# A change to a kernel

A Trainium2 kernel in raw Bass. Each change is traced through the code before it is run; then its result is given, and at the end why.

## The inputs

From the reference program:

~~~python
kernel_name = 'mk_decoder_preln_d2_seqx_r4_310a38'
~~~

The reference program's inputs, by name, type and shape:

~~~text
x: float32 [2, 1024, 256]
ctx_1024: float32 [2, 154, 256]
mask_SxS2_bk0: bool [1024, 154]
L0_attn_norm_g: float32 [256]
L0_attn_norm_b: float32 [256]
L0_attn_qw: float32 [256, 256]
L0_attn_kw: float32 [256, 256]
L0_attn_vw: float32 [256, 256]
L0_attn_ow: float32 [256, 256]
L0_attn_ob: float32 [256]
L0_attn_ffn_norm_g: float32 [256]
L0_attn_ffn_norm_b: float32 [256]
L0_attn_w1: float32 [512, 256]
L0_attn_b1: float32 [512]
L0_attn_w2: float32 [256, 512]
L0_attn_b2: float32 [256]
L0_xattn_w_q: float32 [256, 256]
L0_xattn_w_k: float32 [256, 256]
L0_xattn_w_v: float32 [256, 256]
L0_xattn_w_o: float32 [256, 256]
L0_ffn_rhs: float32 [256, 256]
L1_attn_Wq: float32 [256, 256]
L1_attn_Wk: float32 [256, 256]
L1_attn_Wv: float32 [256, 512]
L1_attn_Wg: float32 [256, 512]
L1_attn_gk_w1: float32 [256, 16]
L1_attn_gk_w2: float32 [16, 256]
L1_attn_gk_b: float32 [256]
L1_attn_Wo: float32 [512, 256]
L1_attn_rms_w: float32 [128]
L1_xattn_wq: float32 [256, 256]
L1_xattn_wk: float32 [256, 256]
L1_xattn_wv: float32 [256, 256]
L1_xattn_wo: float32 [256, 256]
L1_ffn_w1: float32 [1024, 256]
L1_ffn_conv_w: float32 [1024, 1, 3]
L1_ffn_conv_b: float32 [1024]
L1_ffn_w2: float32 [256, 1024]
~~~

## The kernel

This version passes the check below. Parts that the changes do not touch are left out, as marked.

~~~python
from contextlib import ExitStack
import math
import numpy as np
import concourse.bass as bass
from concourse import mybir
F32 = mybir.dt.float32
BF16 = mybir.dt.bfloat16
U8 = mybir.dt.uint8
ALU = mybir.AluOpType
ACT = mybir.ActivationFunctionType
AXX = mybir.AxisListType.X
P = 128
B, T, D = 2, 1024, 256
N = B * T
NT = N // P
BLK = 512
NB = N // BLK
SUB = BLK // P
KD = D // P
# ... lines 20 to 22 left out
PAIR = 2 * CTX
# ... lines 24 to 26 left out
LR = 16
FH = 1024
NC = FH // P
EPS = 1e-5
# ... lines 31 to 36 stand in the diff
    g = np.exp(np.linspace(math.log(1 / 32), math.log(1 / 512), H).astype(np.float32)).astype(np.float32)
    return (np.float32(1.0) - g).astype(np.float64)
def constants():
    c = {}
# ... lines 41 to 43 left out
    c["ident"] = np.eye(P)
    c["group_mean"] = (p[:, None] // 16 == p[None, :] // 16) / 16.0
    c["parity"] = np.stack([(p // DH) % 2 == 0, (p // DH) % 2 == 1], 1)
    even = (dim_head % 2 == 0)
    c["col_parity"] = np.broadcast_to(np.stack([even, ~even]).reshape(1, 2 * D), (P, 2 * D))
# ... lines 49 to 55 left out
    c["decay"] = dm.reshape(P, -1)
    c["k_decay"] = g[dim_head][None, :] ** (P - 1 - p)[:, None]
    qd = np.stack([g[dim_head[kk * P:(kk + 1) * P]][:, None] ** (p + 1)[None, :] for kk in range(2)], 1)
    c["q_decay"] = (qd / math.sqrt(DH)).reshape(P, -1)
# ... lines 60 to 68 left out
    at = 0
# ... lines 70 to 85 left out
class Chain:
    def __init__(self, eng, sem):
        self.eng, self.sem, self.base, self.n, self.off = eng, sem, 0, 0, 0
    def begin(self, i, per):
        self.per, self.n, self.off = per, 0, i * per
# ... lines 91 to 94 left out
    def end(self, trips=1):
        assert self.n == self.per, (self.n, self.per)
        self.base += self.per * trips
        self.n, self.off = 0, 0
# ... lines 99 to 113 left out
def normalise(nc, R, dve, i, xn, last_sem):
    for s in range(SUB):
        ins = nc.vector.tensor_scalar(
            xn[:, s * D:(s + 1) * D], R.x[:, tokens(i, s)],
            R.mv[:, bass.ds(i * (2 * SUB) + 2 * s, 1)], R.rstd[:, bass.ds(i * SUB + s, 1)],
            ALU.subtract, ALU.mult)
    ins.then_inc(last_sem, 1)
def turn(nc, ps, xn, ident, last_sem, bank0=0):
    for k in range(KD):
        for s in range(SUB):
            ins = nc.tensor.transpose(ps[:, bank0 + k, s * P:(s + 1) * P],
                                      xn[:, s * D + k * P:s * D + (k + 1) * P], ident)
    ins.then_inc(last_sem, 1)
def carried(eng, sem):
    eng.sem_inc(sem, 1)
def block_stats(nc, R, chain, carrier, i):
    carried(chain.eng, carrier)
    for s in range(SUB):
        ins = nc.vector.bn_stats(R.st[:, 6 * s:6 * s + 6], R.x[:, tokens(i, s)])
    chain.link(ins)
    carried(chain.eng, carrier)
    for s in range(SUB):
        ins = nc.vector.bn_aggr(R.st_mv[:, 2 * s:2 * s + 2], R.st[:, 6 * s:6 * s + 6])
    chain.link(ins)
    chain.link(nc.vector.tensor_scalar(R.mv[:, bass.ds(i * (2 * SUB), 2 * SUB)], R.st_mv[:, :], 1.0, None, ALU.mult))
def rstd_stage(nc, R, name, loaded=False):
    R.sem.next_stage()
    with ExitStack() as ctx:
        var_ready = R.sem(f"{name}_var_ready")
        own = R.sem(f"{name}_own")
        rstd_done = R.sem(f"{name}_rstd_done")
        block = ctx.enter_context(nc.Block())
        @block.vector
# ... lines 147 to 152 stand in the diff
            dve.wait_ge(own, 1 + ONE)
            nc.vector.reciprocal(R.rv[:, :], R.rv[:, :]).then_inc(var_ready, 1)
        @block.scalar
        def _(act):
            act.wait_ge(var_ready, 1 + ONE)
            nc.scalar.activation(R.rstd[:, :], R.rv[:, :], ACT.Sqrt).then_inc(rstd_done, 1)
def load_stage(nc, R, A):
    R.sem.next_stage()
    with ExitStack() as ctx:
        own = R.sem("load_own")
        shift_rows = ctx.enter_context(nc.sbuf_tensor("shift_rows", [16, 4 * PAIR], F32))
        carrier = R.sem("load_carrier")
        block = ctx.enter_context(nc.Block())
        @block.gpsimd
        def _(pool):
            pool.wait_ge(R.s_c, FIRST_DMAS)
            nc.gpsimd.tensor_copy(R.ident_b[:, :], R.t["ident"][:, :])
# ... lines 170 to 191 stand in the diff
        def sem(n):
            return (R.sem(f"{name}_{n}"))
        def sb(n, w):
            return ctx.enter_context(nc.sbuf_tensor(f"{name}_{n}", [P, w], F32))
# ... lines 196 to 198 left out
        ps = ctx.enter_context(nc.psum_tensor(f"{name}_ps", [P, 512], F32))
        block = ctx.enter_context(nc.Block())
        v = lambda t: t[:, :].rearrange("p (q c) -> p q c", c=2)
        @block.vector
        def _(dve):
            chain = Chain(dve, own)
            chain.begin(0, 15)
# ... lines 206 to 230 left out
        def _(pe):
            pe.wait_ge(moments_ready, 1 + ONE)
            nc.tensor.matmul(ps[:, 0:8], R.t["group_mean"][:, :], gin[:, :], start=True, stop=True).then_inc(groups_ready, 1)
        @block.scalar
# ... lines 235 to 241 stand in the diff
            return (R.sem(f"ch_{n}"))
        xn_ready, y_saved, turned, xt_saved, own, carrier = (sem(n) for n in ("xn_ready", "y_saved", "turned", "xt_saved", "own", "carrier"))
# ... lines 244 to 260 stand in the diff
            with pool.Fori(0, NB) as i:
                pool.wait_ge(xn_ready, i + 1 + ONE)
                nc.gpsimd.tensor_tensor(
                    R.y[:, tokens(i, 0, SUB)].rearrange("p (s d) -> p s d", d=D),
                    xn[:, :].rearrange("p (s d) -> p s d", d=D),
                    R.t["ob"][:, :].unsqueeze(1).to_broadcast([P, SUB, D]), ALU.add).then_inc(y_saved, 1)
        @block.tensor
        def _(pe):
# ... lines 269 to 283 stand in the diff
RET_TAIL = "Y3 T3 B".split()
def retention_stage(nc, R):
    R.sem.next_stage()
    with ExitStack() as ctx:
        def sem(n):
            return (R.sem(f"ret_{n}"))
        def sb(n, w):
            return ctx.enter_context(nc.sbuf_tensor(f"ret_{n}", [P, w], F32))
        (xg_ready, q_ready, qk_ready, q_saved, k_saved, qd_ready, qn_ready, qroot_ready, kv_ready, ktok_saved, kroot_ready, v_ready,
         s_ready, a_ready, o_ready, o_saved, su_ready, state_ready, y_ready, y_made, yt_ready, yt_saved, y_kept, upd_own, own, rk_own, rq_own, carrier) = (
            sem(n) for n in "xg_ready q_ready qk_ready q_saved k_saved qd_ready qn_ready qroot_ready kv_ready ktok_saved kroot_ready v_ready "
            "s_ready a_ready o_ready o_saved su_ready state_ready y_ready y_made yt_ready yt_saved y_kept upd_own own rk_own rq_own carrier".split())
# ... lines 296 to 304 left out
        ps = ctx.enter_context(nc.psum_tensor("ret_ps", [P, 8, 512], F32))
        KV, Y, O, U = 4, 5, 6, 7
        W = R.t
        block = ctx.enter_context(nc.Block())
        less = lambda c: max(c - 1, 0) if isinstance(c, int) else c - 1
        def schedule(eng):
            for st in RET_HEAD:
                yield st[0], 0, 0, 0
            with eng.Fori(0, NB - 1) as i:
# ... lines 314 to 316 left out
                    yield st[0], s, ii, ii * SUB + s
            for st in RET_CHUNKS + RET_TAIL:
                s = int(st[1:] or 0)
# ... lines 320 to 326 stand in the diff
            for st, s, i, c in schedule(dve):
                b = s % 2
                if st == "X":
                    dve.wait_ge(kv_ready, i * SUB + ONE)
                    for k in range(KD):
                        ins = nc.vector.tensor_scalar(
                            xg[:, k * BLK:(k + 1) * BLK], R.xt[:, bass.ds(i * BLK + k * N, BLK)],
                            R.g_scale[:, bass.ds(i + k * 4, 1)], R.g_shift[:, bass.ds(i + k * 4, 1)], ALU.mult, ALU.add)
                    ins.then_inc(xg_ready, 1)
                    dve.wait_ge(state_ready, i * (SUB + 1) + ONE)
                    nc.vector.tensor_scalar(state[:, :], state[:, :], W["keep"][:, bass.ds(i, 1)], None, ALU.mult).then_inc(state_ready, 1)
                elif st == "J":
                    dve.wait_ge(qk_ready, i + 1 + ONE)
                    for par in range(2):
                        ins = nc.vector.tensor_scalar(kp[par][:, :].rearrange("p (k n) -> p k n", k=KD), ps[:, 2:4, :],
                                                      W["parity"][:, par:par + 1], None, ALU.mult)
# ... lines 343 to 349 left out
                elif st == "K":
# ... lines 351 to 359 left out
                        nc.vector.scalar_tensor_tensor(vp[b][par][:, :], vps, rk[:, 0:1], W["col_parity"][:, par * D:(par + 1) * D], ALU.mult, ALU.mult)
                    nc.vector.scalar_tensor_tensor(vd[b][:, :], vps, rk[:, 0:1], W["k_decay"][:, :], ALU.mult, ALU.mult).then_inc(v_ready, 1)
                elif st == "S":
                    dve.wait_ge(s_ready, c + 1 + ONE)
                    dve.wait_ge(o_ready, c + ONE)
                    for grp in range(4):
                        nc.vector.tensor_tensor(a[:, grp * 512:(grp + 1) * 512], ps[:, grp, :],
                                                W["decay"][:, grp * 512:(grp + 1) * 512], ALU.mult).then_inc(a_ready, 1)
                elif st == "O":
                    dve.wait_ge(su_ready, c + 1 + ONE)
                    dve.wait_ge(state_ready, c + i + 1 + ONE)
                    nc.vector.tensor_tensor(
                        upd[:, :].rearrange("p (k n) -> p k n", k=KD), ps[:, U, 0:D].rearrange("p (k n) -> p k n", k=KD),
                        W["same_head"][:, :].unsqueeze(1).to_broadcast([P, KD, P]), ALU.mult).then_inc(upd_own, 1)
                    dve.wait_ge(upd_own, c + 1 + ONE)
                    for k in range(KD):
                        ins = nc.vector.scalar_tensor_tensor(
                            state[:, k * P:(k + 1) * P], state[:, k * P:(k + 1) * P], W["chunk_decay"][:, k:k + 1],
# ... lines 378 to 387 left out
                elif st == "B":
                    dve.wait_ge(yt_saved, i * SUB + SUB + ONE)
                    carried(dve, carrier)
                    for k in range(KD):
                        ins = nc.vector.bn_stats(R.cst[:, bass.ds(i * 6 + k * 24, 6)], R.xt[:, bass.ds(i * BLK + k * N, BLK)])
# ... lines 393 to 399 stand in the diff
                    pool.wait_ge(o_ready, i * SUB + ONE)
                    for k in range(KD):
                        ins = nc.gpsimd.tensor_tensor(
                            qd[:, k * BLK:(k + 1) * BLK].rearrange("p (s n) -> p s n", n=P), qt[:, k * BLK:(k + 1) * BLK].rearrange("p (s n) -> p s n", n=P),
                            W["q_decay"][:, k * P:(k + 1) * P].unsqueeze(1).to_broadcast([P, SUB, P]), ALU.mult)
                    ins.then_inc(qd_ready, 1)
                elif st == "Y":
                    pool.wait_ge(y_made, c + 1 + ONE)
# ... lines 408 to 414 stand in the diff
                    pe.wait_ge(xg_ready, i + 1 + ONE)
                    pe.wait_ge(a_ready, i * SUB * 4 + ONE)
                    for n, w in enumerate(("qw", "kw")):
# ... lines 418 to 430 left out
                elif st == "K":
                    pe.wait_ge(ktok_saved, c + ONE)
                    pe.wait_ge(v_ready, c + ONE)
                    for k in range(KD):
                        ins = nc.tensor.matmul(ps[:, KV, :], xg[:, k * BLK + s * P:k * BLK + (s + 1) * P],
                                               W["kvw"][:, k * 512:(k + 1) * 512], start=(k == 0), stop=(k == KD - 1))
# ... lines 437 to 481 left out
                        ins = nc.tensor.matmul(ps[:, Y, 0:D], ot[:, kk * P:(kk + 1) * P], W["ow"][:, kk * D:(kk + 1) * D],
                                               start=(kk == 0), stop=(kk == KD - 1))
# ... lines 484 to 487 left out
                        ins = nc.tensor.transpose(ps[:, Y, k * P:(k + 1) * P], ynew[:, k * P:(k + 1) * P], W["ident"][:, :])
                    ins.then_inc(yt_ready, 1)
        @block.scalar
        def _(act):
            for st, s, i, c in schedule(act):
# ... lines 493 to 510 left out
                elif st == "A":
                    act.wait_ge(o_ready, c + 1 + ONE)
                    act.wait_ge(y_ready, c + ONE)
                    nc.scalar.activation(ot[:, :], ps[:, O, 0:D], ACT.Copy).then_inc(o_saved, 1)
                elif st == "T":
                    act.wait_ge(yt_ready, c + 1 + ONE)
                    for k in range(KD):
                        ins = nc.scalar.activation(R.xt[:, bass.ds(i * BLK + k * N + s * P, P)], ps[:, Y, k * P:(k + 1) * P], ACT.Copy)
                    ins.then_inc(yt_saved, 1)
FFN_STEPS = "H1 V0 H0 V1".split()
def ffn_stage(nc, R):
    R.sem.next_stage()
    with ExitStack() as ctx:
        def sem(n):
            return (R.sem(f"ffn_{n}"))
        def sb(n, w):
            return ctx.enter_context(nc.sbuf_tensor(f"ffn_{n}", [P, w], F32))
        xg_ready, h_ready, act_ready, out_ready, xy_added, x_done, own, carrier = (
            sem(n) for n in "xg_ready h_ready act_ready out_ready xy_added x_done own carrier".split())
        HB = BLK // 2
        xg, hs = ([sb(f"{n}{h}", w) for h in range(2)] for n, w in (("xg", KD * HB), ("hs", 4 * HB)))
        ps = ctx.enter_context(nc.psum_tensor("ffn_ps", [P, 8, 512], F32))
# ... lines 533 to 538 stand in the diff
                for st in FFN_STEPS:
                    h, ii = int(st[1]), i + 1 if st == "H0" else i
                    yield st[0], h, ii, ii * 2 + h
            for st in ("H1", "V0", "V1"):
                yield st[0], int(st[1]), NB - 1, (NB - 1) * 2 + int(st[1])
        @block.vector
        def _(dve):
# ... lines 546 to 552 stand in the diff
                            R.g_scale[:, bass.ds(i + k * 4, 1)], R.g_shift[:, bass.ds(i + k * 4, 1)], ALU.mult, ALU.add)
                    ins.then_inc(xg_ready, 1)
                else:
                    dve.wait_ge(out_ready, n + 1 + ONE)
                    dve.wait_ge(xy_added, i + 1 + ONE)
                    nc.vector.tensor_tensor(R.x[:, tokens(i, 2 * h, 2)], ps[:, OUT + h, :], R.x[:, tokens(i, 2 * h, 2)], ALU.add).then_inc(x_done, 1)
                    if h == 1:
                        dve.wait_ge(x_done, i * 2 + 2 + ONE)
                        chain.begin(i, 3)
                        block_stats(nc, R, chain, carrier, i)
        @block.gpsimd
        def _(pool):
            with pool.Fori(0, NB) as i:
                pool.wait_ge(xg_ready, i * 2 + 1 + ONE)
                nc.gpsimd.tensor_tensor(R.x[:, tokens(i, 0, SUB)], R.x[:, tokens(i, 0, SUB)], R.y[:, tokens(i, 0, SUB)],
                                        ALU.add).then_inc(xy_added, 1)
        @block.tensor
        def _(pe):
            for st, h, i, n in schedule(pe):
                if st == "H":
# ... lines 573 to 586 stand in the diff
                                                   W["w2"][:, m * D:(m + 1) * D], start=(m == 0), stop=(m == 3))
                    ins.then_inc(out_ready, 1)
        @block.scalar
        def _(act):
# ... lines 591 to 597 stand in the diff
                    ins.then_inc(act_ready, 1)
ROW0 = (0, MT[0], MT[0] + MT[1])
PROLOGUE = "X Q M0 M1 M2 M3 M4 M5 M6 M7 P".split()
UNITS = ("T0 T1 Q N0 T2 N1 M0 T3 N2 M1 T4 N3 M2 T5 M3 O W0 T6 M4 T7 M5 T8 M6 T9 M7 W1 T10 T11 F P W2".split(),
         "X T0 T1 N0 T2 N1 Q T3 N2 M0 T4 N3 M1 T5 M2 W0 T6 M3 T7 M4 T8 M5 T9 M6 W1 T10 M7 T11 F P W2".split())
EPILOGUE = "N0 N1 N2 N3 O".split()
def xattn_stage(nc, R, layer):
    zero_mask = layer == 0
    L = f"xa{layer}_"
    R.sem.next_stage()
    with ExitStack() as ctx:
        def sem(n):
            return (R.sem(L + n))
        def sb(n, w, dt=F32):
            return ctx.enter_context(nc.sbuf_tensor(L + n, [P, w], dt))
        (xn_ready, turned, xt_saved, c_copied, q_ready, q_saved, k_ready, k_saved, v_ready, v_saved,
         sc_ready, sc_copied, zero_found, sc_made, max_made, parts_ready, mt_ready, mt_saved, s_ready, nz_ready, t_ready,
         e_ready, w_ready, od_ready, o_saved, out_ready, x_done, mask_ready, mask_own, parts_own, o_own, tail_own,
         carrier, pool_carrier) = (
            sem(n) for n in "xn_ready turned xt_saved c_copied q_ready q_saved k_ready k_saved v_ready v_saved "
            "sc_ready sc_copied zero_found sc_made max_made parts_ready mt_ready mt_saved s_ready nz_ready t_ready "
            "e_ready w_ready od_ready o_saved out_ready x_done mask_ready mask_own parts_own o_own tail_own "
            "carrier pool_carrier".split())
        xn, xt, cs = sb("xn", SUB * D), sb("xt", KD * BLK), sb("cs", KD * PAIR)
# ... lines 622 to 631 left out
        ps = ctx.enter_context(nc.psum_tensor(L + "ps", [P, 8, 512], F32))
# ... lines 633 to 638 left out
        block = ctx.enter_context(nc.Block())
# ... lines 640 to 664 left out
        def _(dve):
            shifts, quotients, tail = Chain(dve, parts_own), Chain(dve, o_own), Chain(dve, tail_own)
            def maximum(u, m):
# ... lines 668 to 673 left out
                at = (m // 2) * 8 + (m % 2) * 4
                nc.vector.tensor_reduce(mx[:, at:at + 4].rearrange("p (g a) -> p g a", a=2), src, AXX, ALU.max).then_inc(max_made, 1)
            for st, n, i, kk, u in schedule(dve):
                if st == "X":
                    dve.wait_ge(turned, i + ONE)
# ... lines 679 to 717 left out
                elif st in ("T", "F") and zero_mask:
# ... lines 719 to 724 left out
                    for t in [n - 2] if st == "T" and n >= 2 else [10, 11] if st == "F" else []:
                        wd, part = MT[t // 4], slice((t % 4) * BLK, (t % 4 + 1) * BLK)
# ... lines 727 to 729 left out
                elif st == "N":
                    c = slice(n * P, (n + 1) * P)
                    dve.wait_ge(od_ready, u * 3 + 3 + ONE)
                    dve.wait_ge(o_saved, u * 4 + n + ONE)
                    dve.wait_ge(out_ready, i + ONE)
                    quotients.begin(u * 4 + n, 2 if zero_mask else 1)
# ... lines 736 to 741 left out
                elif st == "O":
                    dve.wait_ge(out_ready, i + 1 + ONE)
                    tail.begin(i, 4)
                    tail.link(nc.vector.tensor_tensor(
                        R.x[:, tokens(i, 0, SUB)].rearrange("p (b n) -> p b n", b=2), ps[:, OD:OD + 2, :],
                        R.x[:, tokens(i, 0, SUB)].rearrange("p (b n) -> p b n", b=2), ALU.add))
                    dve.sem_inc(x_done, 1)
# ... lines 749 to 755 stand in the diff
                    nc.gpsimd.tensor_copy(cs[:, :], W["ctx"][:, bass.ds(i * (KD * PAIR), KD * PAIR)]).then_inc(c_copied, 1)
                    if not zero_mask:
                        pool.wait_ge(mask_ready, i + ONE)
                        nc.gpsimd.tensor_copy(mf[:, :], W["mask"][:, bass.ds(i * (SUB * CTX), SUB * CTX)]).then_inc(mask_own, 1)
                        pool.wait_ge(mask_own, i * 2 + 1 + ONE)
                        carried(pool, pool_carrier)
                        nc.gpsimd.tensor_scalar(mf[:, :], mf[:, :], -1.0, BIG, ALU.add, ALU.mult).then_inc(mask_own, 1)
                        pool.wait_ge(mask_own, i * 2 + 2 + ONE)
                        nc.gpsimd.tensor_copy(
                            mb[:, bass.ds(i * (SUB * PAIR), SUB * PAIR)].rearrange("p (s a k) -> p s a k", s=SUB, a=2),
                            mf[:, :].rearrange("p (s k) -> p s k", k=CTX).unsqueeze(2).to_broadcast([P, SUB, 2, CTX])).then_inc(mask_ready, 1)
                elif st == "M" and zero_mask:
                    pool.wait_ge(zero_found, u * 8 + n + 1 + ONE)
                    nc.gpsimd.tensor_tensor(sc_pen[n % 3][:, :], sc_sb[n % 3][:, :], sc_pen[n % 3][:, :], ALU.add).then_inc(sc_made, 1)
        @block.tensor
        def _(pe):
            for st, n, i, kk, u in schedule(pe):
# ... lines 773 to 784 left out
                elif st == "Q":
                    pe.wait_ge(xt_saved, i + 1 + ONE)
# ... lines 787 to 840 left out
                elif st == "W":
                    pe.wait_ge(weights_ready, u * 12 + 4 * n + 4 + ONE)
                    if n == 0:
                        pe.wait_ge(o_saved, u * 4 + ONE)
                        if kk == 0:
                            pe.wait_ge(x_done, i + ONE)
# ... lines 847 to 852 left out
                elif st == "O":
# ... lines 854 to 858 left out
                    ins.then_inc(out_ready, 1)
        @block.scalar
        def _(act):
            for st, n, i, kk, u in schedule(act):
                if st == "X":
                    act.wait_ge(turned, i + 1 + ONE)
                    act.wait_ge(q_ready, i * 2 + ONE)
                    nc.scalar.activation(xt[:, :].rearrange("p (k n) -> p k n", k=KD), ps[:, 5:7, :], ACT.Copy).then_inc(xt_saved, 1)
                elif st == "Q":
                    act.wait_ge(q_ready, u + 1 + ONE)
                    nc.scalar.activation(qt[kk][:, :], ps[:, Q_B, :], ACT.Copy, scale=0.25).then_inc(q_saved, 1)
                elif st == "M" and zero_mask:
                    act.wait_ge(sc_ready, u * 8 + n + 1 + ONE)
                    act.wait_ge(sc_made, u * 8 + max(n - 2, 0) + ONE)
                    nc.scalar.activation(sc_sb[n % 3][:, :].rearrange("p (g k) -> p g k", g=2), ps[:, 5:7, 0:PAIR], ACT.Copy).then_inc(sc_copied, 1)
                elif st == "P":
                    act.wait_ge(mt_ready, u + 1 + ONE)
                    nc.scalar.activation(mt[0:16, :], ps[0:16, Q_B, 0:256].bitcast(BF16), ACT.Copy).then_inc(mt_saved, 1)
                elif st == "T" and n > 0 or st == "F":
                    t = n - 1 if st == "T" else 11
                    wd, part = MT[t // 4], slice((t % 4) * BLK, (t % 4 + 1) * BLK)
                    act.wait_ge(t_ready, u * 12 + t + 1 + ONE)
                    if zero_mask:
                        act.wait_ge(w_ready, u * 12 + max(t - 3, 0) + ONE)
                        to = e
                    else:
                        act.wait_ge(od_ready, u * 3 + (1 if t >= 8 else 0) + ONE)
                        to = w[(kk + t // 4) % 2]
                    nc.scalar.activation(to[0:wd, part], ps[0:wd, t % 3, :], ACT.Exp).then_inc(e_ready, 1)
def int8_stage(nc, R):
    R.sem.next_stage()
    with ExitStack() as ctx:
        def sem(n):
            return (R.sem(f"i8_{n}"))
        def sb(n, w, dt=F32):
            return ctx.enter_context(nc.sbuf_tensor(f"i8_{n}", [P, w], dt))
        (rs_ready, rs_row_ready, wq_ready, xq_ready, turned, xt_saved, out_ready, x_done, own, round_own, tail_own, carrier) = (
            sem(n) for n in "rs_ready rs_row_ready wq_ready xq_ready turned xt_saved out_ready x_done own round_own tail_own carrier".split())
        wmax, wrow, wf, wq = sb("wmax", KD), sb("wrow", D), sb("wf", KD * D), sb("wq", KD * D, BF16)
        winv = sb("winv", D)
        xn, am, ri, ls = sb("xn", SUB * D), sb("am", SUB), sb("ri", SUB), sb("ls", NT)
        xq, xt, sc = sb("xq", SUB * D, BF16), sb("xt", KD * BLK, BF16), sb("sc", SUB * D)
        ps = ctx.enter_context(nc.psum_tensor("i8_ps", [P, 8, 512], F32))
        W = R.t
        block = ctx.enter_context(nc.Block())
        xtp = [ps[:, k, 0:256].bitcast(BF16) for k in range(KD)]
        @block.vector
        def _(dve):
# ... lines 907 to 924 left out
            def rounded(i):
# ... lines 926 to 936 left out
                dve.wait_ge(turned, i + ONE)
# ... lines 938 to 940 left out
                nc.vector.tensor_scalar(xq[:, :], xn[:, :], -MAGIC, None, ALU.add).then_inc(xq_ready, 1)
            def scaled(i):
                tail.begin(i, 5)
                dve.wait_ge(out_ready, i + 1 + ONE)
# ... lines 945 to 948 left out
                dve.sem_inc(x_done, 1)
# ... lines 950 to 957 left out
        def _(pe):
            pe.wait_ge(rs_ready, 1 + ONE)
            for k in range(KD):
                ins = nc.tensor.matmul(ps[:, 2, k * P:(k + 1) * P], wmax[:, k:k + 1].to_broadcast([P, P]), W["ident"][:, :], start=True, stop=True)
            ins.then_inc(rs_row_ready, 1)
            def turns(i):
                pe.wait_ge(xq_ready, i + 1 + ONE)
                pe.wait_ge(xt_saved, i + ONE)
                for k in range(KD):
                    for s in range(SUB):
                        ins = nc.tensor.transpose(xtp[k][:, s * P:(s + 1) * P], xq[:, s * D + k * P:s * D + (k + 1) * P], R.ident_b[:, :])
                ins.then_inc(turned, 1)
            def products(i):
                pe.wait_ge(xt_saved, i + 1 + ONE)
                pe.wait_ge(x_done, i + ONE)
                for s in range(SUB):
                    for k in range(KD):
                        ins = nc.tensor.matmul(ps[:, 4 + s, 0:D], xt[:, k * BLK + s * P:k * BLK + (s + 1) * P], wq[:, k * D:(k + 1) * D],
                                               start=(k == 0), stop=(k == KD - 1))
                ins.then_inc(out_ready, 1)
            pe.wait_ge(wq_ready, 1 + ONE)
            with pe.Fori(0, NB) as i:
                turns(i)
                products(i)
        @block.scalar
        def _(act):
            with act.Fori(0, NB) as i:
                act.wait_ge(turned, i + 1 + ONE)
                act.wait_ge(out_ready, i + ONE)
                for k in range(KD):
                    ins = nc.scalar.activation(xt[:, k * BLK:(k + 1) * BLK], xtp[k], ACT.Copy)
                ins.then_inc(xt_saved, 1)
# ... lines 990 to 993 left out
def gla_stage(nc, R):
    R.sem.next_stage()
    with ExitStack() as ctx:
        def sem(n):
            return (R.sem(f"gla_{n}"))
        def sb(n, w, dt=F32):
            return ctx.enter_context(nc.sbuf_tensor(f"gla_{n}", [P, w], dt))
        (xn_ready, turned, xt_saved, q_mm, q_saved, k_mm, k_saved, g1_mm, g1_saved, gl_mm, z_ready, zneg_ready,
         e_ready, l_ready, g_ready, gate_mm, gate_e, gate_ready, sums_mm, c_ready, eq_ready, q1_ready, kt_mm,
         es_ready, kd_ready, v_mm, v_saved, scores_mm, a_ready, sst_ready, su_mm, state_done, o_mm, og_ready, sq_ready,
         log_ready, rr_ready, on_ready, ot_mm, ot_saved, out_mm, x_done, own, carrier) = (
            sem(n) for n in "xn_ready turned xt_saved q_mm q_saved k_mm k_saved g1_mm g1_saved gl_mm z_ready zneg_ready "
# ... lines 1006 to 1008 left out
        xn, xt, qt, kt = sb("xn", SUB * D), sb("xt", KD * BLK), sb("qt", KD * BLK), sb("kt", KD * BLK)
# ... lines 1010 to 1015 left out
        ps = ctx.enter_context(nc.psum_tensor("gla_ps", [P, 8, 512], F32))
        W = R.t
        block = ctx.enter_context(nc.Block())
# ... lines 1019 to 1036 left out
        def _(dve):
# ... lines 1038 to 1043 left out
            for st, s, i, c in schedule(dve):
                b = s % 2
                if st == "X":
                    dve.wait_ge(turned, i + ONE)
# ... lines 1048 to 1076 left out
                elif st == "M":
                    dve.wait_ge(state_done, c + i + ONE)
                    if s == 0:
                        nc.vector.tensor_scalar(state[:, :], state[:, :], W["keep"][:, bass.ds(i, 1)], None, ALU.mult).then_inc(state_done, 1)
# ... lines 1081 to 1107 left out
                elif st == "w":
                    dve.wait_ge(out_mm, i * 2 + s + 1 + ONE)
                    nc.vector.tensor_tensor(R.x[:, tokens(i, 2 * s, 2)], ps[:, 3, :], R.x[:, tokens(i, 2 * s, 2)], ALU.add).then_inc(x_done, 1)
                elif st == "S":
                    dve.wait_ge(x_done, i * 2 + 2 + ONE)
# ... lines 1113 to 1115 left out
        def _(pool):
            with pool.Fori(0, NB) as i:
                pool.wait_ge(gate_e, i + 1 + ONE)
                nc.gpsimd.tensor_tensor(gate[:, :].rearrange("p (s n) -> p s n", s=SUB), gate[:, :].rearrange("p (s n) -> p s n", s=SUB),
                                        W["rms_w"][:, :].unsqueeze(1).to_broadcast([P, SUB, 512]), ALU.mult).then_inc(gate_ready, 1)
        @block.tensor
        def _(pe):
            def project(bank, w, xs, signal):
# ... lines 1124 to 1127 left out
                ins.then_inc(signal, 1)
            for st, s, i, c in schedule(pe):
# ... lines 1130 to 1135 left out
                elif st == "1":
                    pe.wait_ge(xt_saved, i + 1 + ONE)
# ... lines 1138 to 1205 left out
                elif st == "t":
                    pe.wait_ge(on_ready, i * 2 + s + 1 + ONE)
                    pe.wait_ge(ot_saved, i * 2 + s + ONE)
                    pe.wait_ge(gate_e, (i + 1 if isinstance(i, int) else i + 2) + ONE)
                    for t, bank in enumerate((7, 4)):
                        for h in range(GH):
                            at = (2 * s + t) * 512 + h * P
                            ins = nc.tensor.transpose(ps[:, bank, h * P:(h + 1) * P], og[:, at:at + P], W["ident"][:, :])
                    ins.then_inc(ot_mm, 1)
                elif st == "w":
                    pe.wait_ge(ot_saved, i * 2 + s + 1 + ONE)
                    pe.wait_ge(x_done, i * 2 + s + ONE)
# ... lines 1218 to 1223 left out
        def _(act):
            for st, s, i, c in schedule(act):
                b = s % 2
                if st == "X":
                    act.wait_ge(turned, i + 1 + ONE)
                    act.wait_ge(v_mm, i * SUB + ONE)
                    nc.scalar.activation(xt[:, :].rearrange("p (k n) -> p k n", k=KD), ps[:, 0:2, :], ACT.Copy).then_inc(xt_saved, 1)
                elif st == "1":
                    act.wait_ge(g1_mm, i + 1 + ONE)
                    act.wait_ge(gl_mm, i + ONE)
                    nc.scalar.activation(g1[0:LR, :], ps[0:LR, 2, :], ACT.Copy).then_inc(g1_saved, 1)
                elif st == "Q":
                    act.wait_ge(q_mm, i + 1 + ONE)
                    act.wait_ge(q1_ready, i * SUB + ONE)
                    nc.scalar.activation(qt[:, :].rearrange("p (k n) -> p k n", k=KD), ps[:, 4:6, :], ACT.Copy).then_inc(q_saved, 1)
# ... lines 1239 to 1241 left out
                elif st == "K":
                    act.wait_ge(k_mm, i + 1 + ONE)
                    nc.scalar.activation(kt[:, 0:BLK], ps[:, 2, :], ACT.Copy)
                    nc.scalar.activation(kt[:, BLK:2 * BLK], ps[:, 6, :], ACT.Copy).then_inc(k_saved, 1)
# ... lines 1246 to 1260 left out
                elif st == "P":
# ... lines 1262 to 1276 left out
                    nc.scalar.activation(v[b][:, :], ps[:, 2, :], ACT.Copy).then_inc(v_saved, 1)
# ... lines 1278 to 1286 left out
                elif st == "t":
# ... lines 1288 to 1290 left out
                    nc.scalar.activation(ot[:, 512:1024], ps[:, 4, :], ACT.Copy).then_inc(ot_saved, 1)
BN_STEPS = "h0 h1 H0 h2 H1 h3 H2 h4 H3 h5 H4 h6 H5 h7 H6 H7 R0 R1 Q0 R2 Q1 V0 R3 Q2 V1 Q3 V2 V3".split()
def bitnet_stage(nc, R):
    R.sem.next_stage()
    with ExitStack() as ctx:
        def sem(n):
            return (R.sem(f"bn_{n}"))
        def sb(n, w, dt=F32):
            return ctx.enter_context(nc.sbuf_tensor(f"bn_{n}", [P, w], dt))
        (sums_own, sums_ready, mean_ready, inv_ready, xn_own, xq_ready, turned, xt_saved, sr_ready, own, h_mm, hs_ready, t0_ready,
         tap_ready, conv_ready, f_ready, tr_mm, r_own, r_ready, q_ready, qt_mm, qt_saved, out_mm, x_done) = (
            sem(n) for n in "sums_own sums_ready mean_ready inv_ready xn_own xq_ready turned xt_saved sr_ready own h_mm hs_ready t0_ready "
# ... lines 1303 to 1306 left out
        ps = ctx.enter_context(nc.psum_tensor("bn_ps", [P, 8, 512], F32))
        W = R.t
        ws, wm, winv = sb("ws", 2), sb("wm", 2), sb("winv", 2)
        with ExitStack() as ctx1:
            def sb1(n, w, dt=F32):
                return ctx1.enter_context(nc.sbuf_tensor(f"bn_{n}", [P, w], dt))
            junk = sb1("junk", KD * FH)
            xn, xq, am, sc, ri = sb1("xn", SUB * D), sb1("xq", SUB * D, BF16), sb1("am", SUB), sb1("sc", SUB), sb1("ri", SUB)
# ... lines 1315 to 1321 left out
            with nc.Block() as block:
                @block.vector
                def _(dve):
                    chain = Chain(dve, xn_own)
                    with dve.Fori(0, NB) as i:
# ... lines 1327 to 1335 left out
                        dve.wait_ge(turned, i + ONE)
# ... lines 1337 to 1342 left out
                        nc.vector.tensor_scalar(xq[:, :], xn[:, :], -MAGIC, None, ALU.add).then_inc(xq_ready, 1)
# ... lines 1344 to 1356 left out
                def _(pe):
                    pe.wait_ge(sums_ready, 1 + ONE)
                    nc.tensor.matmul(ps[:, 7, 0:2], W["ones"][:, :], ws[:, :], start=True, stop=True).then_inc(mean_ready, 1)
                    with pe.Fori(0, NB) as i:
                        pe.wait_ge(xq_ready, i + 1 + ONE)
                        pe.wait_ge(xt_saved, i + ONE)
                        for k in range(KD):
                            for s in range(SUB):
                                ins = nc.tensor.transpose(ps[:, k, 0:256].bitcast(BF16)[:, s * P:(s + 1) * P], xq[:, s * D + k * P:s * D + (k + 1) * P],
                                                          R.ident_b[:, :])
                        ins.then_inc(turned, 1)
                        for s in range(SUB):
                            ins = nc.tensor.matmul(ps[:, 2, s * P:(s + 1) * P], sc[:, s:s + 1].to_broadcast([P, P]), W["ident"][:, :], start=True, stop=True)
                        ins.then_inc(sr_ready, 1)
                @block.scalar
                def _(act):
                    nc.scalar.activation(junk[:, :], W["bw1"][:, :], ACT.Abs, accum_out=ws[:, 0:1]).then_inc(sums_own, 1)
                    act.wait_ge(sums_own, 1 + ONE)
                    nc.scalar.activation(junk[:, :], W["bw2"][:, :], ACT.Abs, accum_out=ws[:, 1:2]).then_inc(sums_ready, 1)
                    with act.Fori(0, NB) as i:
                        act.wait_ge(turned, i + 1 + ONE)
                        for k in range(KD):
                            nc.scalar.activation(xq_t[:, bass.ds(i * BLK + k * HX + 1, BLK)], ps[:, k, 0:256].bitcast(BF16), ACT.Copy)
                        act.wait_ge(sr_ready, i + 1 + ONE)
                        nc.scalar.activation(srow[:, bass.ds(i * BLK + 1, BLK)], ps[:, 2, :], ACT.Copy).then_inc(xt_saved, 1)
# ... lines 1382 to 1386 left out
        with nc.Block() as block:
# ... lines 1388 to 1393 left out
            def _(dve):
                for st, c, i, n, used in schedule(dve):
# ... lines 1396 to 1415 left out
                    elif st == "R":
# ... lines 1417 to 1420 left out
                        dve.wait_ge(x_done, i * SUB + ONE)
# ... lines 1422 to 1433 left out
                    elif st == "V":
                        dve.wait_ge(out_mm, n + 1 + ONE)
                        nc.vector.scalar_tensor_tensor(R.x[:, tokens(i, c)], ps[:, OUT, 0:D], os[:, c:c + 1], R.x[:, tokens(i, c)],
                                                       ALU.mult, ALU.add).then_inc(x_done, 1)
            @block.tensor
            def _(pe):
                for st, c, i, n, used in schedule(pe):
# ... lines 1441 to 1468 left out
                    elif st == "V":
                        pe.wait_ge(qt_saved, n + 1 + ONE)
                        pe.wait_ge(x_done, n + ONE)
# ... lines 1472 to 1475 left out
            def _(act):
                for st, c, i, n, used in schedule(act):
                    b = c % 2
                    if st == "h":
                        act.wait_ge(hs_ready, n + 1 + ONE)
                        act.wait_ge(conv_ready, used + ONE)
                        nc.scalar.activation(t0[b][:, :], hs[b][:, 0:BLK], ACT.Identity, scale=W["conv_w"][:, 3 * c:3 * c + 1],
                                             bias=W["conv_b"][:, c:c + 1]).then_inc(t0_ready, 1)
                    elif st == "H":
                        act.wait_ge(conv_ready, n + 1 + ONE)
                        nc.scalar.activation(f[:, c * BLK:(c + 1) * BLK], f[:, c * BLK:(c + 1) * BLK], ACT.Silu).then_inc(f_ready, 1)
                    elif st == "Q":
                        act.wait_ge(qt_mm, n + 1 + ONE)
                        act.wait_ge(out_mm, used + ONE)
                        nc.scalar.activation(hqt[b][:, :], ps[:, QT, :].bitcast(BF16), ACT.Copy).then_inc(qt_saved, 1)
def store_stage(nc, R, out):
    R.sem.next_stage()
    with ExitStack() as ctx:
        stored = R.sem("stored")
        block = ctx.enter_context(nc.Block())
        @block.sync
        def _(sp):
            sp.dma_start(out.rearrange("b (t p) d -> p (b t) d", p=P),
                         R.x[:, :].rearrange("p (t d) -> p t d", d=D)).then_inc(stored, 16)
            sp.wait_ge(stored, 16 + ONE)
def program(nc, A, out, stages=99, only=None):
    R = Space()
    with ExitStack() as ctx:
        def sb(n, w, dt=F32):
            return ctx.enter_context(nc.sbuf_tensor(n, [P, w], dt))
        R.x, R.mv, R.rv, R.rstd = sb("x_res", NT * D), sb("mv", 2 * NT), sb("rv", NT), sb("rstd", NT)
        R.st, R.st_mv = sb("st", 6 * SUB), sb("st_mv", 2 * SUB)
        R.order = [n for n in A if n not in ("x", "shift_rows")]
        R.t = {n: sb(f"w_{n}", A[n].shape[1], A[n].dtype) for n in R.order}
# ... lines 1510 to 1519 stand in the diff
                def sb2(n, w, dt=F32):
# ... lines 1521 to 1527 stand in the diff
                ffn_stage(nc, R)
        later = (lambda: xattn_stage(nc, R, 0), lambda: int8_stage(nc, R), lambda: gla_stage(nc, R),
                 lambda: xattn_stage(nc, R, 1), lambda: bitnet_stage(nc, R))
# ... lines 1531 to 1537 stand in the diff
    k = max(w.shape[0] // P, 1)
    return np.ascontiguousarray(w.reshape(k, -1, w.shape[1]).transpose(1, 0, 2).reshape(-1, k * w.shape[1]))
def cols(v):
    return np.ascontiguousarray(v.reshape(-1, P).T)
def bcast(v):
    return np.ascontiguousarray(np.broadcast_to(v[None, :], (P, v.shape[0])))
def layout(inp):
# ... lines 1545 to 1547 left out
    a["ident"], a["group_mean"] = f32.pop("ident"), f32.pop("group_mean")
    a["ob"] = bcast(n["L0_attn_ob"])
    a["gn1"] = np.concatenate([cols(n["L0_attn_norm_g"]), cols(n["L0_attn_norm_b"])], 1)
    a["gn2"] = np.concatenate([cols(n["L0_attn_ffn_norm_g"]), cols(n["L0_attn_ffn_norm_b"])], 1)
    a["qw"], a["kw"] = rows(n["L0_attn_qw"].T), rows(n["L0_attn_kw"].T)
    a["kvw"] = rows(np.concatenate([n["L0_attn_kw"].T, n["L0_attn_vw"].T], 1))
    a["ow"] = rows(n["L0_attn_ow"].T)
    a["b2"] = bcast(n["L0_attn_b2"])
    a["w1"], a["b1"], a["w2"] = rows(n["L0_attn_w1"].T), cols(n["L0_attn_b1"]), rows(n["L0_attn_w2"].T)
# ... lines 1557 to 1586 left out
~~~

## The check

Each version is built for the chip and then run in the instruction-level simulator with its race detector on. The run must end, and the outputs must be finite and agree with the reference within bounds. A version can fail by a data race, a semaphore race, a deadlock, NaN or inf, wrong values, a read of memory that it has not written, or a refusal by the build. The simulator fills memory that was never written with NaN and refuses most reads of bytes that still belong to an earlier tile.

## Change 1, to the kernel above

~~~diff
--- before.py
+++ after.py
@@ -31,6 +31,8 @@
 MAGIC = 12582912.0
 BIG = 1e30
 FIRST = ("shift_rows", "ident", "group_mean", "ob", "gn1")
+SECOND = ("kvw", "qw", "kw", "ow", "parity", "col_parity", "decay", "k_decay", "q_decay", "chunk_decay", "same_head", "keep",
+          "b2", "gn2", "w1", "b1", "w2")
 FIRST_DMAS = 16 * len(FIRST)
 ONE = 1
 def gammas():
@@ -147,6 +149,7 @@
         def _(dve):
             if loaded:
                 dve.wait_ge(R.s_w, R.all_w)
+                dve.wait_ge(R.s_r, R.all_r)
                 dve.wait_ge(R.s_c, FIRST_DMAS)
             nc.vector.tensor_scalar(R.rv[:, :], R.mv[:, :].rearrange("p (t c) -> p t c", c=2)[:, :, 1],
                                     EPS, None, ALU.add).then_inc(own, 1)
@@ -170,22 +173,25 @@
             nc.gpsimd.tensor_copy(R.shift_rows[0:16, :], shift_rows[:, :])
         @block.sync
         def _(sp):
-            sp.dma_start(R.x[:, :].rearrange("p (t d) -> p t d", d=D),
-                         A["x"].rearrange("b (t p) d -> p (b t) d", p=P)).then_inc(R.s_x, 16)
+            for i in range(NB):
+                at = slice((i % (NB // B)) * BLK, (i % (NB // B) + 1) * BLK)
+                sp.dma_start(R.x[:, i * SUB * D:(i + 1) * SUB * D].rearrange("p (t d) -> p t d", d=D),
+                             A["x"][i // (NB // B), at, :].rearrange("(t p) d -> p t d", p=P)).then_inc(R.s_x, 16)
             sp.dma_start(shift_rows[:, :], A["shift_rows"]).then_inc(R.s_c, 16)
             for n in FIRST[1:]:
                 sp.dma_start(R.t[n][:, :], A[n]).then_inc(R.s_c, 16)
-            for n in R.order:
-                if n not in FIRST:
-                    sp.dma_start(R.t[n][0:A[n].shape[0], :], A[n]).then_inc(R.s_w, 16)
         @block.vector
         def _(dve):
-            dve.wait_ge(R.s_x, 16)
             chain = Chain(dve, own)
             with dve.Fori(0, NB) as i:
+                dve.wait_ge(R.s_x, i * 16 + 16)
                 chain.begin(i, 3)
                 block_stats(nc, R, chain, carrier, i)
                 chain.end(NB)
+def load_rest(nc, R, A, sp):
+    for names, signal in ((R.second, R.s_r), (R.third, R.s_w)):
+        for n in names:
+            sp.dma_start(R.t[n][0:A[n].shape[0], :], A[n]).then_inc(signal, 16)
 def affine_stage(nc, R, name, gn):
     R.sem.next_stage()
     with ExitStack() as ctx:
@@ -235,7 +241,7 @@
         def _(act):
             act.wait_ge(var_ready, 1 + ONE)
             nc.scalar.activation(gr[:, :], tmp[:, :], ACT.Sqrt).then_inc(rstd_ready, 1)
-def to_channels_stage(nc, R):
+def to_channels_stage(nc, R, A):
     R.sem.next_stage()
     with ExitStack() as ctx:
         def sem(n):
@@ -244,17 +250,26 @@
         xn = ctx.enter_context(nc.sbuf_tensor("ch_xn", [P, SUB * D], F32))
         ps = ctx.enter_context(nc.psum_tensor("ch_ps", [P, 2, 512], F32))
         block = ctx.enter_context(nc.Block())
+        @block.sync
+        def _(sp):
+            load_rest(nc, R, A, sp)
         @block.vector
         def _(dve):
-            with dve.Fori(0, NB) as i:
-                dve.wait_ge(turned, i + ONE)
+            def normal(i):
+                dve.wait_ge(turned, i * 2 + ONE)
                 dve.wait_ge(y_saved, i + ONE)
                 normalise(nc, R, dve, i, xn, xn_ready)
-                dve.wait_ge(xt_saved, i + 1 + ONE)
+            def channel_stats(i):
+                dve.wait_ge(xt_saved, i * 2 + 2 + ONE)
                 carried(dve, carrier)
                 for k in range(KD):
                     ins = nc.vector.bn_stats(R.cst[:, bass.ds(i * 6 + k * 24, 6)], R.xt[:, bass.ds(i * BLK + k * N, BLK)])
                 ins.then_inc(own, 1)
+            normal(0)
+            with dve.Fori(0, NB - 1) as i:
+                normal(i + 1)
+                channel_stats(i)
+            channel_stats(NB - 1)
         @block.gpsimd
         def _(pool):
             pool.wait_ge(R.s_c, FIRST_DMAS)
@@ -269,15 +284,17 @@
             pe.wait_ge(R.s_c, FIRST_DMAS)
             with pe.Fori(0, NB) as i:
                 pe.wait_ge(xn_ready, i + 1 + ONE)
-                pe.wait_ge(xt_saved, i + ONE)
-                turn(nc, ps, xn, R.t["ident"][:, :], turned)
+                for k in range(KD):
+                    pe.wait_ge(xt_saved, i * 2 + ONE)
+                    for s in range(SUB):
+                        ins = nc.tensor.transpose(ps[:, k, s * P:(s + 1) * P], xn[:, s * D + k * P:s * D + (k + 1) * P], R.t["ident"][:, :])
+                    ins.then_inc(turned, 1)
         @block.scalar
         def _(act):
             with act.Fori(0, NB) as i:
-                act.wait_ge(turned, i + 1 + ONE)
                 for k in range(KD):
-                    ins = nc.scalar.activation(R.xt[:, bass.ds(i * BLK + k * N, BLK)], ps[:, k, :], ACT.Copy)
-                ins.then_inc(xt_saved, 1)
+                    act.wait_ge(turned, i * 2 + k + 1 + ONE)
+                    nc.scalar.activation(R.xt[:, bass.ds(i * BLK + k * N, BLK)], ps[:, k, :], ACT.Copy).then_inc(xt_saved, 1)
 RET_HEAD = "X J R K0".split()
 RET_CHUNKS = "S0 O0 K1 A0 S1 Y0 O1 K2 T0 A1 S2 Y1 O2 K3 T1 A2 S3 Y2 O3 T2 A3".split()
 RET_TURN = "X J Y3 T3 R K0 B".split()
@@ -320,7 +337,7 @@
                 yield st[0], s, NB - 1, (NB - 1) * SUB + s
         @block.vector
         def _(dve):
-            dve.wait_ge(R.s_w, R.all_w)
+            dve.wait_ge(R.s_r, R.all_r)
             nc.vector.memset(ones[:, :], 1.0)
             nc.vector.memset(state[:, :], 0.0).then_inc(own, 1)
             dve.wait_ge(own, 1 + ONE)
@@ -393,7 +410,7 @@
                     ins.then_inc(own, 1)
         @block.gpsimd
         def _(pool):
-            pool.wait_ge(R.s_w, R.all_w)
+            pool.wait_ge(R.s_r, R.all_r)
             for st, s, i, c in schedule(pool):
                 if st == "J":
                     pool.wait_ge(q_saved, i + 1 + ONE)
@@ -408,7 +425,7 @@
                     nc.gpsimd.tensor_tensor(R.y[:, tokens(i, s)], ynew[:, :], W["b2"][:, :], ALU.add).then_inc(y_kept, 1)
         @block.tensor
         def _(pe):
-            pe.wait_ge(R.s_w, R.all_w)
+            pe.wait_ge(R.s_r, R.all_r)
             for st, s, i, c in schedule(pe):
                 b = s % 2
                 if st == "J":
@@ -533,6 +550,7 @@
         OUT = 4
         W = R.t
         block = ctx.enter_context(nc.Block())
+        before = lambda n: max(n - 1, 0) if isinstance(n, int) else n - 1
         def schedule(eng):
             yield "H", 0, 0, 0
             with eng.Fori(0, NB - 1) as i:
@@ -546,7 +564,7 @@
             chain = Chain(dve, own)
             for st, h, i, n in schedule(dve):
                 if st == "H":
-                    dve.wait_ge(h_ready, n + ONE)
+                    dve.wait_ge(h_ready, before(n) + ONE)
                     for k in range(KD):
                         ins = nc.vector.tensor_scalar(
                             xg[h][:, k * HB:(k + 1) * HB], R.xt[:, bass.ds(i * BLK + k * N + h * HB, HB)],
@@ -573,14 +591,14 @@
                     pe.wait_ge(xg_ready, n + 1 + ONE)
                     for m in range(4):
                         if m == 0:
-                            pe.wait_ge(act_ready, n + ONE)
+                            pe.wait_ge(act_ready, before(n) + ONE)
                         for k in range(KD):
                             ins = nc.tensor.matmul(ps[:, 2 * h + m // 2, (m % 2) * HB:(m % 2 + 1) * HB], W["w1"][:, k * F1 + m * P:k * F1 + (m + 1) * P],
                                                    xg[h][:, k * HB:(k + 1) * HB], start=(k == 0), stop=(k == KD - 1))
                     ins.then_inc(h_ready, 1)
                 else:
                     pe.wait_ge(act_ready, n + 1 + ONE)
-                    pe.wait_ge(x_done, n + ONE)
+                    pe.wait_ge(x_done, before(n) + ONE)
                     for s in range(2):
                         for m in range(4):
                             ins = nc.tensor.matmul(ps[:, OUT + h, s * D:(s + 1) * D], hs[h][:, m * HB + s * P:m * HB + (s + 1) * P],
@@ -591,7 +609,7 @@
             for st, h, i, n in schedule(act):
                 if st == "H":
                     act.wait_ge(h_ready, n + 1 + ONE)
-                    act.wait_ge(out_ready, (n - 1 if h else n) + ONE)
+                    act.wait_ge(out_ready, before(n) + ONE)
                     for m in range(4):
                         ins = nc.scalar.activation(hs[h][:, m * HB:(m + 1) * HB], ps[:, 2 * h + m // 2, (m % 2) * HB:(m % 2 + 1) * HB],
                                                    ACT.Silu, bias=W["b1"][:, m:m + 1])
@@ -749,7 +767,6 @@
                     block_stats(nc, R, tail, carrier, i)
         @block.gpsimd
         def _(pool):
-            pool.wait_ge(R.s_w, R.all_w)
             for st, n, i, kk, u in schedule(pool):
                 if st == "X":
                     pool.wait_ge(v_ready, i * 2 + ONE)
@@ -1510,10 +1527,15 @@
         R.eps = R.t["eps"]
         R.ident_b, R.shift_rows = sb("ident_b", P, BF16), sb("shift_rows_b", 4 * PAIR, BF16)
         R.sem = Semaphores(nc)
-        R.s_x, R.s_c, R.s_w = (ctx.enter_context(nc.semaphore(n)) for n in ("x_loaded", "first_loaded", "weights_loaded"))
-        R.all_w = 16 * (len(R.order) - len(FIRST) + 1)
+        R.s_x, R.s_c, R.s_r, R.s_w = (ctx.enter_context(nc.semaphore(n)) for n in ("x_loaded", "first_loaded", "layer0_loaded", "weights_loaded"))
+        R.second = [n for n in R.order if n in SECOND]
+        R.third = [n for n in R.order if n not in FIRST and n not in SECOND]
+        R.all_r, R.all_w = 16 * len(R.second), 16 * len(R.third)
         load_stage(nc, R, A)
-        rstd_stage(nc, R, "ln0", only is not None)
+        alone = only is not None and only > 0
+        if alone:
+            load_rest(nc, R, A, nc.sync)
+        rstd_stage(nc, R, "ln0", alone)
         wanted = lambda n: n == only if only is not None else n < stages
         if wanted(0):
             with ExitStack() as ctx2:
@@ -1521,7 +1543,7 @@
                     return ctx2.enter_context(nc.sbuf_tensor(n, [P, w], dt))
                 R.y, R.xt, R.cst = sb2("y_res", NT * D), sb2("xt", KD * N), sb2("cst", 48)
                 R.g_scale, R.g_shift = sb2("g_scale", 8), sb2("g_shift", 8)
-                to_channels_stage(nc, R)
+                to_channels_stage(nc, R, A)
                 affine_stage(nc, R, "gn1", R.t["gn1"])
                 retention_stage(nc, R)
                 affine_stage(nc, R, "gn2", R.t["gn2"])
@@ -1531,7 +1553,7 @@
         for n, stage in enumerate(later, 1):
             if wanted(n):
                 if n != only:
-                    rstd_stage(nc, R, f"ln{n}")
+                    rstd_stage(nc, R, f"ln{n}", n == 1)
                 stage()
         store_stage(nc, R, out)
 def rows(w):
~~~

### Trace

1. The hunks in order.
 - Constants: a tuple `SECOND` of 17 weight names.
 - `rstd_stage`: one added wait on `R.s_r` when `loaded`.
 - `load_stage`: the single x DMA becomes four, all incrementing `R.s_x`. The vector wait moves into the loop as `i * 16 + 16`. The remaining weight loads leave for `load_rest`.
 - `to_channels_stage`: gains an argument and a sync program that loads the rest. The vector loop is skewed by one, and `turned` and `xt_saved` now count two per block (`ch_xn`, `ch_ps` banks 0 and 1).
 - `retention_stage`: three waits change from `R.s_w` to `R.s_r`.
 - `ffn_stage`: four waits are relaxed through `before(n)` (`xg`, `hs`, banks 0 to 5).
 - `xattn_stage`: the pool wait on `R.s_w` goes.
 - `program`: new semaphore, lists, totals, `alone`, the call argument, and `loaded` for ln1.

2. The x load slices. NB = 2048/512 = 4 and NB // B = 2. For i = 0..3 the batch is 0,0,1,1 and the rows are 0:512, 512:1024, 0:512, 512:1024. The target is columns i*1024 to (i+1)*1024, viewed as [128, 4, 256]; the source, rearranged `(t p) d -> p t d`, is [128, 4, 256]. The old order `p (b t) d` places batch 1 at tile 8, which is i = 2 at column 2048. Shapes and places agree.

3. The x semaphore. Four DMAs are issued back to back on sync with no wait between them, each `.then_inc(R.s_x, 16)`. The consumer is `dve.wait_ge(R.s_x, i * 16 + 16)`, followed by `block_stats`, which reads `R.x[:, tokens(i, s)]`. The thresholds are 16, 32, 48 and 64. Does 16 mean that the first slice has landed?
 The Trainium skill's DMA page says that the 16 is made of separate increments from engines that finish independently, and that completion is not FIFO per issuing engine. With two DMAs in flight on one semaphore, a wait for the earlier one's total can be met by the later one's early increments. Here each slice has 128 partitions, so k = 16. The value 16 can be, for example, 15 increments of DMA 0 and one of DMA 1, with a group of partitions of slice 0 still unwritten.
 Trip 0 (threshold 16) can be met by any of the four DMAs, trip 1 (32) and trip 2 (48) likewise. Only trip 3 (64) needs every increment. No other line orders DMA 1 after the DVE's wait for DMA 0.
 The old wait of 16 was the full total of the only DMA on that semaphore. `FIRST_DMAS`, `all_r` and `all_w` are totals too, so `s_x` is the only DMA semaphore now waited on at partial values. This stays open as a fault: a wait that different increments can meet, with a possible stale read behind it.

4. First and rest loads. The first DMAs on `s_c` number 5: `shift_rows` plus four names, 80 increments, equal to `FIRST_DMAS`. `R.all_r` is 16 per name of `R.second`, and `load_rest` issues exactly those names on `R.s_r`; the same holds for `third` and `R.s_w`. Both totals can be reached. The old extra name in `all_w` (+1) accounted for `shift_rows`, which is in FIRST but not in `R.order`; the new lengths need no such term.

5. Who waits before the first read? The printed retention reads are `keep`, `parity`, `col_parity`, `k_decay`, `decay`, `same_head`, `chunk_decay`, `q_decay`, `b2`, `kvw`, `ow`, the `qw`/`kw` loop, and `ident`. All but `ident` are in SECOND, and `ident` is in FIRST. FFN reads `w1`, `b1` and `w2`, and affine reads `gn2`; all are in SECOND. `R.eps` is in the third group; whether a left-out retention line reads it cannot be seen.
 For the later stages, ln1 is called with `n == 1`, so its vector program waits for `R.s_w`, `R.s_r` and `R.s_c` totals before xattn. That replaces the removed pool wait, provided that the end of a block joins the engines. `R.rstd`, written by ACT under a never-awaited `rstd_done` and read by DVE in the next stage, already rests on that join.

6. `to_channels_stage`, with counts taken above ONE. DVE: `normal(0)` waits for turned 0 and y_saved 0. Loop trip 0: `normal(1)` waits for turned 2 and y_saved 1, then `channel_stats(0)` waits for xt_saved 2. Trip 2: `normal(3)` waits for turned 6, then stats(2) for xt_saved 6. Last: stats(3) waits for 8.
 PE block i: both k wait for xt_saved 2i, then increment turned to 2i+1 and 2i+2. ACT waits for 2i+k+1 and increments after each bank. The overwrite of `xn` for block i+1 needs both transposes of block i (turned 2i+2) and the pool read (y_saved i+1), and has both. PE writes bank 1 while ACT may read bank 0, which are different banks. Bank k is rewritten in block i+1 only after xt_saved 2i+2.
 Can the skew deadlock? `normal(i+1)` needs PE and pool work on block i, which needs xn_ready i+1, already given. PE block i+1 needs ACT block i, which needs only PE block i. No cycle.

7. `ffn_stage`. The n order is H0, then H1, V0, H2, V1, H3 and so on, to V7. `before(0)` is 0; symbolic n is at least 1.
 - DVE H n waits for h_ready n-1: H matmuls 0..n-2 are done. The previous reader of `xg[h]` is n-2.
 - PE H n waits for act_ready n-1: ACT read banks 2h, 2h+1 for n-2.
 - PE V n waits for x_done n-1: DVE read bank 4+h for n-2.
 - ACT H n waits for out_ready n-1: PE read `hs[h]` for n-2.
 Middle case H n = 4 (h = 0): its thresholds are 3, covering index 2, the same parity. Last case n = 7: threshold 6 covers index 5. Each ring of two is protected, and concurrent accesses use different banks. ACT H2 needs out_ready 1, from V0, which PE issues before H2, so progress holds.

8. Other operands. The new DMAs move tiles between DRAM and SBUF from sync, without a cast by the printed tile dtypes. The transposes keep the fp32 operands of the old helper. With `only` None, `alone` is False, so `load_rest` runs once, in to_channels.

9. Weighing. FFN, the skewed channel stage and the split weight totals close. The partial waits on `s_x` do not: increments of four concurrent DMAs can meet 16, 32 and 48 in different mixtures. This is met in the first stage, ahead of everything else. The semaphore ambiguity is the direct form, and the data race on `R.x` follows from it. The remaining doubt is whether the checker treats DMAs of one queue as completing in order; by the DMA page the chip does not. The forecast is a semaphore race in `load_stage`.

Verdict before the run: it fails with a semaphore race (chance of passing: 22 in 100).

### Result

The version failed with a semaphore race.

~~~text
SemaphoreRace: DVE (I-80) waits for semaphore $100 x_loaded >= 16, which can be met by SP (I-59) (incremented it to 16) and also by SP (I-62) (incremented it to 64): on hardware the wait may pass after either.
~~~

## Trying a fix

Step 3 found this. The DVE's `R.s_x` wait for 16 (I-80) can be met by SP I-59's increment to 16 or I-62's to 64. Each later x DMA must be ordered after its predecessor's full count; a sync wait before its issue supplies that and keeps the four slices.

~~~diff
--- before.py
+++ after.py
@@ -176,4 +176,6 @@
             for i in range(NB):
                 at = slice((i % (NB // B)) * BLK, (i % (NB // B) + 1) * BLK)
+                if i > 0:
+                    sp.wait_ge(R.s_x, i * 16)
                 sp.dma_start(R.x[:, i * SUB * D:(i + 1) * SUB * D].rearrange("p (t d) -> p t d", d=D),
                              A["x"][i // (NB // B), at, :].rearrange("(t p) d -> p t d", p=P)).then_inc(R.s_x, 16)
~~~

Sync waits for 16, 32 and 48 before the second, third and fourth x DMA, so every increment that a DVE wait leaves out follows those it counts. Each wait needs only DMAs already issued, so no cycle arises. The totals and DVE thresholds stay the same. The doubt lies in later stages that the first failure hid, chiefly the relaxed FFN waits and left-out retention reads of weights in the third group. Chance of passing: 85 in 100.

The patched version passed the check.

The pass confirms that the three sync waits remove the race and that no second fault stopped the run; nothing ran on a chip. They cure it with more order than needed: the x DMAs no longer overlap, and sync issues the `R.s_c` loads only after the wait for 48. "must be ordered after its predecessor's full count" is too strong: one semaphore per slice, each waited for at 16, would also do.

## Why change 1 failed

The deciding rule is the one that step 3 takes from the Trainium skill's DMA page: a wait below the total in flight on a semaphore does not name a DMA. An increment left out of the wait is safe when it is ordered after the wait, or after the increments that the wait counted. Before the change one DMA fed `R.s_x`, so 16 was its total. That page reports stale partitions from this on trn2, so a chip can be harmed: `bn_stats` may read `R.x` before its slice arrives (not run on a chip).

The trace in hindsight. Step 3 decided it. Step 7 is false in "symbolic n is at least 1": V0 stands inside the loop with n = `ii * 2 + h`, which is 0 on trip 0, so `before(n)` is -1 and the wait is for 0 after `ONE`. It is met at once, and nothing precedes V0 on bank 4, so that step's closing stands. Step 5 left the join at a block's end and a possible `R.eps` read to unseen lines. The patched version keeps the four x slices, the weight split, the skewed channel loop and the FFN waits, so none of them fails the check. The first result also settles step 9's doubt: the checker does not treat one queue's DMAs as completing in order.

To carry over. When one DMA load is split into several in flight on the same semaphore, check that every wait asks for the full total outstanding; for a partial threshold, give each DMA its own semaphore, or issue the next DMA only after the earlier total has arrived or after the consumer's wait has passed, whichever queue issues them.
